# Grey-scale dilation with learned penalties, group normalisation and attention gates

A Trainium2 kernel in raw Bass, and a series of changes to it. Each change is traced through the code, then its result is given.

The kernel walks `schedule()`: five steps `g` of four blocks, each block a hardware loop over eight channels. In step `g` it dilates image pair `g` while the attention of pair `g - 1` is computed from the scratch tensor `x1_d`. SP loads halo tiles, penalty rows and offset rows. DVE runs the taps as fused subtract-and-max over shifted views, always 12 of them and then groups of nine up to a count that Pool reduces. ACT takes exponential sums, statistics and PSUM evacuations, PE does the small folds and the gate matmuls, and Pool moves the `at` tiles in and out. The order between engines comes from counting semaphores whose wait values are computed mostly from the channel number `n` or the round numbers `ls`, `ka` and `kb`.

## The inputs

The reference program's inputs, by name, type and shape:

~~~text
x: float32 [8, 32, 512, 512]
L0_conv_finsler_params: float32 [32, 6]
L1_conv_w_ck: float32 [1, 32]
L1_conv_b_ck: float32 [1]
L1_conv_w_cq: float32 [32, 32]
L1_conv_b_cq: float32 [32]
L1_conv_w_sk: float32 [32, 32]
L1_conv_b_sk: float32 [32]
L1_conv_w_sq: float32 [32, 32]
L1_conv_b_sq: float32 [32]
L1_conv_w_f: float32 [32, 64]
L1_conv_b_f: float32 [32]
~~~

## The kernel

This version passes the check below. Parts that the changes do not touch are left out, as marked.

~~~python
from contextlib import ExitStack
import numpy as np
import concourse.bass as bass
from concourse import mybir
ALU = mybir.AluOpType
ACT = mybir.ActivationFunctionType
F32 = mybir.dt.float32
BF16 = mybir.dt.bfloat16
I32 = mybir.dt.int32
AX_X = mybir.AxisListType.X
RMAX = bass.bass_isa.ReduceOp.max
B, C, H, W = 8, 32, 512, 512
HW = H * W
P = 128
PAIRS = B // 2
R = 5
KS = 2 * R + 1
TAPS = KS * KS - 1
QUARTERS = 4
BANDS = P // (2 * QUARTERS)
TR, TC = H // BANDS, W // QUARTERS
HR, HC = TR + 2 * R, TC + 2 * R
BLK = TR * TC
XLEN = HR * HC + 12
CENTRE = R * HC + R
GC = 16
EPS = 1e-5
NEG = -1e30
ALPHA = 0.65
E_EXP = 2.0 * ALPHA / (2.0 * ALPHA - 1.0)
NU = (2.0 * ALPHA - 1.0) * (2.0 * ALPHA) ** (-E_EXP)
FIRST = 8
FIXED = 12
GRP = 9
NEAR = 5
GROUPS = (TAPS - FIXED) // GRP
BETA = 8.0
OFFS = 24.0
KCAP = 16.5
AT = 4096
CH = 1024
NCH = AT // CH
LOADS = 16 * 4 * QUARTERS
STORES = 16 * 2 * QUARTERS
BW = 32
MT = AT // BW
QB = TAPS // QUARTERS
CONSTS = 2 + 5 * 4 + 2 * 4 + 3 * 4 + 2
_W = dict(ident=P, same=P, qfold=P, bd=P, img=2, fold=32, sel=8 * P, iota=TAPS, radial=TAPS, offq=QB)
# ... lines 50 to 53 left out
NCONST = _at
# ... lines 55 to 57 left out
    def put(name, a):
        c[:, CO[name][0]:CO[name][1]] = a
# ... lines 60 to 81 left out
def build(nc, x, fp, w_ck, b_ck, w_cq, b_cq, w_sk, b_sk, w_sq, b_sq, w_f, b_f, cst_d, basis_d, tie_d, out):
    x1_d = nc.dram_tensor("x1_scratch", [B, C, H, W], F32, kind="Internal").ap()
    ktab_d = nc.dram_tensor("ktab_scratch", [C, 2 * TAPS], F32, kind="Internal").ap()
    otab_d = nc.dram_tensor("otab_scratch", [C, TAPS], I32, kind="Internal").ap()
    with ExitStack() as ctx:
        def sb(name, shape, dt=F32):
            return ctx.enter_context(nc.sbuf_tensor(name, shape, dt))
        def sem(name):
            return ctx.enter_context(nc.semaphore(name))
# ... lines 91 to 131 left out
        def carve(rows, n):
            nonlocal carved
            carved += n
            return gxf[0:rows, carved - n:carved]
        wraw = carve(32, 5 * P).rearrange("p (i m) -> p i m", i=5)
        wckr, fpt, basis = carve(1, P), carve(6, P), carve(6, TAPS)
        kk, kq, rank, sums = (carve(P, n) for n in (TAPS, QB, QB, 2 * TAPS))
        krow_o, orow_o = carve(32, 2 * TAPS), carve(32, TAPS).bitcast(I32)
        col = sb("col", [P, 24])
        skb = sb("skb", [P, BW])
        skr = sb("skr", [P, BW])
        classes = sb("classes", [32, 2, BW])
        pp = sb("pp", [32, BW])
        (W_SUM, W_NORM, W_INV, W_ALPHA, W_IALPHA, W_IDEN, WS_SUM, RM, BIASV, BIASZ, SKSUM, ASUM, ZC, KP, UC,
         REL, GATE, RG, R5, BIASO, TMP, WCOL, WRC, C_EK) = range(24)
        def cc(i):
            return col[:, i:i + 1]
        def const(name):
            return cst[:, CO[name][0]:CO[name][1]]
        ident = const("ident")
        sel = const("sel").rearrange("p (k m) -> p k m", k=8)
        ps_mix = ctx.enter_context(nc.psum_tensor("ps_mix", [P, CH], F32))
        ps_y = ctx.enter_context(nc.psum_tensor("ps_y", [P, CH], F32))
        ps_g = ctx.enter_context(nc.psum_tensor("ps_g", [P, CH], F32))
        ps_col = ctx.enter_context(nc.psum_tensor("ps_col", [P, 512], F32))
        ps_t = ctx.enter_context(nc.psum_tensor("ps_t", [P, 512], F32))
# ... lines 158 to 195 left out
        selk_set = sem("selk_set")
        wj_set = sem("wj_set")
        out_st = [sem(f"out_st{s}") for s in range(2)]
        to_pe = sem("to_pe")
        to_act = sem("to_act")
        to_pool = sem("to_pool")
        pe_small = sem("pe_small")
        act_small = sem("act_small")
        dve_small = sem("dve_small")
        passed = sem("passed")
        tabs_small = sem("tabs_small")
        block = ctx.enter_context(nc.Block())
        def loop(eng, count, body):
            with eng.Fori(0, count // 2) as i:
                for u in range(2):
                    body(i, u)
        def own_wait(eng, semaphore, value):
            eng.wait_ge(semaphore, value)
            eng.sem_inc(passed, 1)
        def schedule():
            for g in range(PAIRS + 1):
                for blk in range(4):
                    yield g, blk
        def halo_loads(eng, g, c, s):
            X = xt[s][:, 0:HR * HC].rearrange("p (r c) -> p r c", c=HC)
            img = x.rearrange("b c h w -> c b h w")
            for q in range(QUARTERS):
                lo = R if q == 0 else 0
# ... lines 224 to 230 left out
                for m in range(2):
                    base = src[0, m, TR - R:TR - R + HR, col0:col0 + n]
                    mid = bass.AP(base.tensor, base.offset, [[TR * W, BANDS - 2], [W, HR], [1, n]])
                    eng.dma_start(X[p0 + 2 + m:p0 + 30:2, :, lo:hi], mid).then_inc(x_in[s], 16)
                eng.dma_start(X[p0 + 30:p0 + 32, 0:TR + R, lo:hi],
                              src[0, :, H - TR - R:H, col0:col0 + n]).then_inc(x_in[s], 16)
        def stat_load(eng, g, c):
            base = x.rearrange("b c h w -> c b (h w)")[bass.ds(c, 1), 2 * g:2 * g + 2, 0:BLK]
            src = bass.AP(base.tensor, base.offset, [[BLK, HW // BLK], [C * HW, 2], [1, BLK]])
            eng.dma_start(pst[:, :], src).then_inc(pst_in, 16)
        @block.sync
        def _(sp):
# ... lines 243 to 247 left out
            with nc.allow_non_contiguous_dma("a few hundred elements, once"):
# ... lines 249 to 251 left out
                for i, b in enumerate((b_sq, b_cq, b_f)):
                    for q in range(4):
                        sp.dma_start(bcol[32 * q:32 * q + 32, i:i + 1],
                                     b.rearrange("(c a) -> c a", a=1)).then_inc(const_in, 16)
                sp.dma_start(bcol[:, 3:4], bass.AP(b_ck.tensor, b_ck.offset, [[0, P], [1, 1]])).then_inc(const_in, 16)
                sp.dma_start(bcol[0:32, 4:5], b_sk.rearrange("(c a) -> c a", a=1)).then_inc(const_in, 16)
            sp.dma_start(accf[:, 0:QB * TAPS], tie_d).then_inc(tie_in, 16)
# ... lines 259 to 261 left out
            def stat_step(g):
                def body(i2, u):
                    n = g * C + 2 * i2 + u
                    sp.wait_ge(pst_free, n + 1)
                    stat_load(sp, g, 2 * i2 + u)
                return body
            loop(sp, C, stat_step(0))
            sp.wait_ge(tabs_out, 32)
            sp.wait_ge(filled, 4)
            for g, blk in schedule():
                if g == PAIRS:
                    continue
                def body(i, u, g=g, blk=blk):
                    i2 = 4 * blk + i
                    c = 2 * i2 + u
                    sp.wait_ge(x_free[u], g * (C // 2) + i2 + 1)
                    krs = bass.AP(ktab_d.tensor, 0, [[2 * TAPS, C], [1, 2 * TAPS]])[bass.ds(c, 1), :]
                    sp.dma_start(krow[:, u, :], bass.AP(krs.tensor, krs.offset, [[0, P], [1, 2 * TAPS]])
                                 ).then_inc(row_in[u], 16)
                    sp.dma_start(orow[:, u, :], otab_d[bass.ds(c, 1), :]).then_inc(row_in[u], 16)
                    halo_loads(sp, g, c, u)
                    if g + 1 < PAIRS:
                        stat_step(g + 1)(i2, u)
                loop(sp, 8, body)
        @block.gpsimd
        def _(pool):
            pool.memset(ones[:, :], 1.0).then_inc(filled, 1)
            pool.memset(xt[0][:, :], NEG).then_inc(filled, 1)
            pool.memset(xt[1][:, :], NEG).then_inc(filled, 1)
            pool.memset(cc(C_EK), -2.0 * OFFS).then_inc(filled, 1)
            def keep_stat(g):
                def body(i2, u):
                    n = g * C + 2 * i2 + u
                    own_wait(pool, ps_step, 3 * n + 3)
                    pool.tensor_copy(px[0][:, bass.ds(2 * i2 + u, 1)], pacc[:, u, 0:1])
                    pool.tensor_copy(px[1][:, bass.ds(2 * i2 + u, 1)], pacc[:, u, 2:3]).then_inc(ps_kept, 1)
                return body
            loop(pool, C, keep_stat(0))
            to_pool_n = 0
            for g, blk in schedule():
                img, phase = divmod(blk, 2)
                if blk == 0 and g < PAIRS:
                    to_pool_n += 1
# ... lines 305 to 308 left out
                if g > 0 and phase == 0:
                    to_pool_n += 1
                    pool.wait_ge(to_pool, to_pool_n)
                    pool.tensor_tensor(wj[:, :, :], wsq.unsqueeze(1).to_broadcast([P, BW, P]),
                                       skr[:, :].unsqueeze(2).to_broadcast([P, BW, P]), ALU.mult).then_inc(wj_set, 1)
                def body(i, u, g=g, blk=blk, img=img, phase=phase):
                    i2 = 4 * blk + i
                    n = g * C + 2 * i2 + u
                    c = 2 * i2 + u
                    if g < PAIRS:
                        own_wait(pool, cur_free[u], g * (C // 2) + i2 + 1)
                        pool.tensor_copy(cur[:, u, :], stat[:, bass.ds(c, 1), :].rearrange("p a k -> p (a k)")
                                         ).then_inc(cur_set, 1)
                        own_wait(pool, cur_set, n + 1)
                        pool.tensor_scalar(diag[:, u, :], ident, cur[:, u, 1:2], None, ALU.mult).then_inc(diag_set, 1)
                    if g > 0:
                        k = 2 * i + u
                        ls = ((g - 1) * 4 + blk) * 8 + k
                        b = 2 * (g - 1) + img
                        for s in range(2):
                            own_wait(pool, at_free[s], ls + 1)
                            src = x1_d[b].rearrange("c h w -> c (h w)").rearrange("c (q f) -> q c f", q=QUARTERS)
                            base = src[:, :, bass.ds((2 * k + s) * AT, AT)]
                            for q in range(QUARTERS):
                                pool.dma_start(at[s][32 * q:32 * q + 32, :], base[q]).then_inc(at_in[s], 16)
                        if phase == 1:
                            kb = ((g - 1) * 2 + img) * 8 + k
                            own_wait(pool, g_ready, 8 * kb)
                            pool.tensor_copy(selk[:, u, :], sel[:, bass.ds(k, 1), :].rearrange("p a m -> p (a m)")
                                             ).then_inc(selk_set, 1)
                    if g < PAIRS:
                        own_wait(pool, sums_in, n + 1)
                        pool.tensor_tensor(bnd[:, 0:2], ex[:, u, 0:4:2], ex[:, u, 1:4:2], ALU.add).then_inc(bnd_step, 1)
                        own_wait(pool, bnd_step, 4 * n + 1)
                        pool.tensor_scalar(bnd[:, 2:4], bnd[:, 0:2], 1e-37, 1.01, ALU.add, ALU.mult
                                           ).then_inc(bnd_step, 2)
                        own_wait(pool, bnd_step, 4 * n + 3)
                        pool.tensor_tensor(bnd[:, 0:1], bnd[:, 2:3], bnd[:, 3:4], ALU.mult).then_inc(bnd_step, 1)
                        own_wait(pool, counted, n + 1)
                        pool.partition_all_reduce(cntm[:, :], cntp[:, u:u + 1], P, RMAX).then_inc(cnt_step, 1)
                        own_wait(pool, cnt_step, 2 * n + 1)
                        pool.tensor_copy(cnt[:, u:u + 1], cntm[0:1, :]).then_inc(cnt_step, 1)
                    if g > 0 and phase == 0:
                        ka = ((g - 1) * 2 + img) * 8 + k
                        own_wait(pool, y_out, 8 * ls + 8)
                        pool.tensor_copy(atab[:, bass.ds(k, 1), :].rearrange("p a k -> p (a k)"), yacc[:, u, :]
                                         ).then_inc(a_kept, 1)
                    if g > 0 and phase == 1:
                        for s in range(2):
                            own_wait(pool, y_out, 8 * ls + 4 * s + 4)
                            dst = out[b].rearrange("c h w -> c (h w)").rearrange("c (q f) -> q c f", q=QUARTERS)
                            base = dst[:, :, bass.ds((2 * k + s) * AT, AT)]
                            for q in range(QUARTERS):
                                pool.dma_start(base[q], at[s][32 * q:32 * q + 32, :]).then_inc(out_st[s], 16)
                    if g < PAIRS - 1:
                        keep_stat(g + 1)(i2, u)
                    if g > 0 and phase == 1:
                        for s in range(2):
                            own_wait(pool, out_st[s], 16 * QUARTERS * (kb + 1))
                            pool.sem_inc(at_free[s], 1)
                    if g < PAIRS:
                        own_wait(pool, xs_step, 4 * n + 4)
                        pool.tensor_copy(p1[0][:, bass.ds(c, 1)], xacc[:, u, 4:5])
                        pool.tensor_copy(p1[1][:, bass.ds(c, 1)], xacc[:, u, 7:8]).then_inc(xs_kept, 1)
                loop(pool, 8, body)
        @block.scalar
        def _(act):
            A = nc.scalar.activation
            for s in range(2):
                act.sem_inc(cur_free[s], 1)
            act.sem_inc(pst_free, 1)
            act_in = 0
            def small_fn(out_, in_, fn, **kw):
                nonlocal act_in
                act_in += 1
                act.wait_ge(to_act, act_in)
                A(out_, in_, fn, **kw).then_inc(act_small, 1)
            act.wait_ge(pe_small, 1)
            A(kk[:, :], small[:, 0:TAPS], ACT.Exp, scale=-E_EXP).then_inc(act_small, 1)
            act.wait_ge(filled, 4)
            act_in += 1
            act.wait_ge(to_act, act_in)
# ... lines 391 to 393 left out
            def stat_tile(g):
                def body(i2, u):
                    n = g * C + 2 * i2 + u
                    act.wait_ge(ps_kept, n)
                    act.wait_ge(pst_in, 16 * n + 16)
                    A(pst[:, :], pst[:, :], ACT.Identity, accum_out=pacc[:, u, 0:1]).then_inc(ps_step, 1)
                    act.wait_ge(ps_step, 3 * n + 1)
                    A(pacc[:, u, 1:2], pacc[:, u, 0:1], ACT.Identity, scale=-1.0 / BLK).then_inc(ps_step, 1)
                    act.wait_ge(ps_step, 3 * n + 2)
                    A(pst[:, :], pst[:, :], ACT.Square, bias=pacc[:, u, 1:2], accum_out=pacc[:, u, 2:3]
                      ).then_inc(ps_step, 1)
                    act.wait_ge(ps_step, 3 * n + 3)
                    act.sem_inc(pst_free, 1)
                return body
            loop(act, C, stat_tile(0))
            for g, blk in schedule():
# ... lines 410 to 423 left out
                def body(i, u, g=g, blk=blk, img=img, phase=phase):
# ... lines 425 to 429 left out
                    def exp_sum(j, src, scale, bias, col_):
                        act.wait_ge(junk_w, 6 * n + j)
                        ins = A(junk[:, 0:src.shape[1]], src, ACT.Exp, scale=cur[:, u, scale:scale + 1],
                                bias=cur[:, u, bias:bias + 1], accum_out=ex[:, u, col_:col_ + 1])
                        ins.then_inc(junk_w, 1)
                        return ins
                    def y_evac(e):
                        s = e // NCH
                        act.wait_ge(y_ready, 8 * ls + e + 1)
                        if phase == 0:
                            A(ps_y[:, :], ps_y[:, :], ACT.Square, bias=cc(BIASV),
                              accum_out=yacc[:, u, e:e + 1]).then_inc(y_out, 1)
                        else:
                            A(at[s][:, e % NCH * CH:(e % NCH + 1) * CH], ps_y[:, :], ACT.Identity,
                              bias=cc(BIASO)).then_inc(y_out, 1)
# ... lines 445 to 475 left out
                    if g < PAIRS:
# ... lines 477 to 489 left out
                        A(xacc[:, u, 0:4], xacc[:, u, 0:4], ACT.Identity, accum_out=xacc[:, u, 4:5]
                          ).then_inc(xs_step, 1)
                        act.wait_ge(xs_step, 4 * n + 1)
                        A(xacc[:, u, 5:6], xacc[:, u, 4:5], ACT.Identity, scale=-1.0 / BLK).then_inc(xs_step, 1)
                        act.wait_ge(xs_step, 4 * n + 2)
                        for j in range(2):
                            act.wait_ge(junk_w, 6 * n + 4 + j)
# ... lines 497 to 499 left out
                        A(xacc[:, u, 0:2], xacc[:, u, 0:2], ACT.Identity, accum_out=xacc[:, u, 7:8]
                          ).then_inc(xs_step, 1)
                        act.wait_ge(csum_ready, n + 1)
                        A(csum[:, bass.ds(c, 1), :].rearrange("p a k -> p (a k)"), ps_col[:, 0:2], ACT.Identity
# ... lines 504 to 507 left out
            for s in range(2):
                act.wait_ge(out_st[s], 16 * QUARTERS * 8 * B)
        @block.tensor
        def _(pe):
            M = nc.tensor.matmul
# ... lines 513 to 515 left out
            def wait_operands():
                nonlocal ins
                ins += 1
                pe.wait_ge(to_pe, ins)
            def rep(a):
                return a.unsqueeze(1).to_broadcast([a.shape[0], QUARTERS, 32])
            pe.wait_ge(const_in, 16 * CONSTS)
            pe.wait_ge(filled, 1)
            M(small[:, 0:TAPS], fpt[:, :], basis[:, :], start=True, stop=True).then_inc(pe_small, 1)
            wait_operands()
            M(small[0:32, 0:2 * TAPS], const("fold"), sums[:, :], start=True, stop=True).then_inc(pe_small, 1)
            for i in range(4):
                wait_operands()
                M(small[:, 0:P], wraw[:, i, :], rep(ident[0:32, 0:32]), start=True, stop=True
                  ).then_inc(pe_small, 1)
            wait_operands()
            M(small[:, 0:P], wckr[:, :], ones[0:1, :], start=True, stop=True).then_inc(pe_small, 1)
            wait_operands()
            M(small[:, 0:1], wck, ones[:, 0:1], start=True, stop=True)
            M(small[:, 1:2], wck, cc(WCOL), start=True, stop=True)
            M(small[0:32, 2:3], wraw[:, 4, 0:32], ones[0:32, 0:1], start=True, stop=True).then_inc(pe_small, 1)
            def stats():
                for _ in range(2):
                    wait_operands()
                    M(small[:, 0:C], const("same"), st[:, 0, :], start=True, stop=True).then_inc(pe_small, 1)
            for g, blk in schedule():
                img, phase = divmod(blk, 2)
                if blk == 0 and g > 0:
                    stats()
                    wait_operands()
                    for f in range(4):
                        last = M(small[:, 2 * f:2 * f + 2], tb4[:, f, :, :].rearrange("p q c -> p (q c)"), ident[:, 0:2], start=True, stop=True)
                    for m in range(2):
                        last = M(small[0:32, 32 * m + 32:32 * m + 64], csum[:, :, m], const("fold"), start=True, stop=True)
                    last.then_inc(pe_small, 1)
                if blk == 0 and g < PAIRS:
                    stats()
                if g > 0 and phase == 0:
                    wait_operands()
                    M(small[:, 0:1], wv[:, :], cols[:, 0, img:img + 1], start=True, stop=True)
                    M(small[:, 1:2], wsq, cc(RM), start=True, stop=True).then_inc(pe_small, 1)
                    wait_operands()
                    M(small[:, 0:BW], ones[0:32, :], pp[:, :], start=True, stop=True).then_inc(pe_small, 1)
                    pe.wait_ge(wj_set, 2 * (g - 1) + img + 1)
                if g > 0 and phase == 1:
                    wait_operands()
                    M(small[:, 0:1], const("qfold"), cc(ASUM), start=True, stop=True).then_inc(pe_small, 1)
                    wait_operands()
                    M(small[:, 0:1], wckp, cc(ZC), start=True, stop=True).then_inc(pe_small, 1)
                    wait_operands()
                    M(small[:, 0:1], wcq, cc(UC), start=True, stop=True)
                    M(small[:, 1:2], wck, cols[:, 3, img:img + 1], start=True, stop=True).then_inc(pe_small, 1)
                    wait_operands()
                    M(small[:, 0:1], wa[:, :], cols[:, 0, img:img + 1], start=True, stop=True
                      ).then_inc(pe_small, 1)
                def body(i, u, g=g, blk=blk, img=img, phase=phase):
                    i2 = 4 * blk + i
# ... lines 573 to 575 left out
                    if g > 0 and phase == 0:
                        ka = ((g - 1) * 2 + img) * 8 + k
                        for s in range(2):
                            pe.wait_ge(z_out, 2 * ka + s)
                            pe.wait_ge(at_in[s], 16 * QUARTERS * (ls + 1))
                            runs = at[s][:, :].rearrange("p (m j) -> p j m", j=BW)
                            for j in range(BW):
                                last = M(ps_t[:, 0:MT], wj[:, j, :], runs[:, j, :], start=(j == 0), stop=(j == BW - 1))
                            last.then_inc(z_ready, 1)
                            for e in range(NCH * s, NCH * s + NCH):
                                pe.wait_ge(y_out, 8 * ls + e)
                                for h in range(2):
                                    lo = e % NCH * CH + 512 * h
                                    last = M(ps_y[:, 512 * h:512 * h + 512], wv[:, :], at[s][:, lo:lo + 512],
                                             start=True, stop=True)
                                last.then_inc(y_ready, 1)
                    if g > 0 and phase == 1:
                        kb = ((g - 1) * 2 + img) * 8 + k
                        def spread(e):
                            q = e // 2
                            pe.wait_ge(gx_ready, 8 * kb + e)
                            for h in range(2):
                                lo = e % 2 * CH + 512 * h
                                last = M(ps_g[:, 512 * h:512 * h + 512], selk[32 * q:32 * q + 32, u, :],
                                         gates[32 * q:32 * q + 32, lo:lo + 512], start=True, stop=True)
                            last.then_inc(g_ready, 1)
                        pe.wait_ge(selk_set, kb + 1)
                        spread(0)
                        for e in range(2 * NCH):
                            if e % NCH == 0:
                                pe.wait_ge(at_in[e // NCH], 16 * QUARTERS * (ls + 1))
                            if e + 1 < 2 * NCH:
                                spread(e + 1)
                            pe.wait_ge(y_out, 8 * ls + e)
                            pe.wait_ge(gx_ready, 8 * kb + e + 1)
                            for h in range(2):
                                lo = e % NCH * CH + 512 * h
                                yh = ps_y[:, 512 * h:512 * h + 512]
                                M(yh, wa[:, :], at[e // NCH][:, lo:lo + 512], start=True, stop=False)
                                last = M(yh, wb[:, :], gx[:, e % 2, 512 * h:512 * h + 512], start=False, stop=True)
                            last.then_inc(y_ready, 1)
                    if g < PAIRS:
                        pe.wait_ge(diag_set, n + 1)
                        pe.wait_ge(tap_done, TAPS * (n + 1))
                        X = xt[u][:, 0:HR * HC].rearrange("p (r c) -> p r c", c=HC)
# ... lines 621 to 638 left out
        def _(dve):
            V = nc.vector
# ... lines 641 to 643 left out
            def link(i):
                nonlocal links
                links += 1
                i.then_inc(dve_small, 1)
                dve.wait_ge(dve_small, links)
            def from_pe():
                nonlocal pe_n
                pe_n += 1
                dve.wait_ge(pe_small, pe_n)
            def from_act():
                nonlocal act_n
                act_n += 1
                dve.wait_ge(act_small, act_n)
            def ts(out_, in_, s1, s2, o0, o1=None):
                if o1 is None:
                    link(V.tensor_scalar(out_, in_, s1, None, o0))
                else:
                    link(V.tensor_scalar(out_, in_, s1, s2, o0, o1))
            def tt(out_, a, b, op):
                link(V.tensor_tensor(out_, a, b, op))
            def stt(out_, a, s, b, o0, o1):
                link(V.scalar_tensor_tensor(out_, a, s, b, o0, o1))
# ... lines 666 to 725 left out
            def stats(sum_, sq):
                link(V.tensor_copy(st[:, 0, :], sum_[:, :]))
                dve.sem_inc(to_pe, 1)
                from_pe()
                link(V.tensor_copy(st[:, 2, :], small[:, 0:C]))
                def grouped(out_, in_, scale, bias):
                    pair = in_.rearrange("p (g a) -> p g a", a=2)
                    tt(st[:, 5, 0:GC], pair[:, :, 0], pair[:, :, 1], ALU.add)
                    ts(out_.rearrange("p (g a) -> p g a", a=2), st[:, 5, 0:GC].unsqueeze(2).to_broadcast([P, GC, 2]),
                       scale, bias, ALU.mult, ALU.add)
                grouped(st[:, 1, :], st[:, 2, :], 0.5 / HW, 0.0)
                stt(st[:, 3, :], sum_[:, :], 1.0 / BLK, st[:, 1, :], ALU.mult, ALU.subtract)
                stt(st[:, 4, :], st[:, 3, :], float(BLK), st[:, 3, :], ALU.mult, ALU.mult)
                tt(st[:, 0, :], st[:, 4, :], sq[:, :], ALU.add)
                dve.sem_inc(to_pe, 1)
                from_pe()
                link(V.tensor_copy(st[:, 7, :], small[:, 0:C]))
                grouped(st[:, 4, :], st[:, 7, :], 0.5 / HW, EPS)
                dve.sem_inc(to_act, 1)
                from_act()
                link(V.reciprocal(st[:, 6, :], st[:, 5, :]))
                tt(st[:, 6, :], st[:, 6, :], st[:, 4, :], ALU.mult)
                tt(st[:, 3, :], st[:, 6, :], st[:, 5, :], ALU.add)
                ts(st[:, 3, :], st[:, 3, :], 0.5, None, ALU.mult)
                link(V.reciprocal(st[:, 6, :], st[:, 3, :]))
            def prepare_pair():
                stats(px[0], px[1])
                link(V.tensor_copy(stat[:, :, 0], st[:, 3, :]))
                link(V.tensor_copy(stat[:, :, 1], st[:, 6, :]))
                stt(stat[:, :, 2], st[:, 1, :], -1.0, st[:, 6, :], ALU.mult, ALU.mult)
                ts(stat[:, :, 3], st[:, 6, :], BETA, None, ALU.mult)
                ts(stat[:, :, 4], stat[:, :, 2], BETA, -OFFS, ALU.mult, ALU.add)
                ts(stat[:, :, 5], st[:, 6, :], -BETA, None, ALU.mult)
                ts(stat[:, :, 6], stat[:, :, 2], -BETA, -OFFS, ALU.mult, ALU.add)
                ts(stat[:, :, 7], st[:, 6, :], 0.0, None, ALU.mult)
                dve.sem_inc(to_pool, 1)
                dve.sem_inc(to_act, 1)
            def prepare_attention():
# ... lines 764 to 766 left out
                stt(st[:, 4, :], st[:, 1, :], -float(HW), st[:, 2, :], ALU.mult, ALU.add)
                tt(tb[:, 3, :], st[:, 4, :], st[:, 6, :], ALU.mult)
                tt(st[:, 4, :], st[:, 7, :], st[:, 6, :], ALU.mult)
                tt(tb[:, 2, :], st[:, 4, :], st[:, 6, :], ALU.mult)
                for q in range(QUARTERS):
                    link(V.tensor_copy(tb4[:, :, q, :], tb[:, :, :]))
                dve.sem_inc(to_pe, 1)
                from_pe()
                link(V.tensor_copy(cols[:, :, :].rearrange("p a b -> p (a b)"), small[:, 0:8]))
                link(V.tensor_copy(classes[:, :, :].rearrange("p a b -> p (a b)"), small[0:32, 32:96]))
            def prepare_gates(img):
                m, r = cols[:, 0, img:img + 1], cols[:, 1, img:img + 1]
                ts(wv[:, :], ipw, r, None, ALU.mult)
                tt(cc(RM), r, m, ALU.mult)
                dve.sem_inc(to_pe, 1)
                from_pe()
                ts(cc(BIASV), small[:, 0:1], -1.0, None, ALU.mult)
                tt(cc(BIASZ), bcol[:, 0:1], small[:, 1:2], ALU.subtract)
                ts(cc(TMP), m, float(HW // BW), None, ALU.mult)
                tt(cc(WRC)[0:32], cc(WS_SUM)[0:32], r[0:32], ALU.mult)
                ts(pp[:, :], classes[:, img, :], cc(TMP)[0:32], cc(WRC)[0:32], ALU.subtract, ALU.mult)
                ts(cc(TMP)[0:32], bcol[0:32, 4:5], float(HW // BW), None, ALU.mult)
                ts(pp[:, :], pp[:, :], cc(TMP)[0:32], None, ALU.add)
                dve.sem_inc(to_pe, 1)
                from_pe()
                ts(skb[:, :], small[:, 0:BW], 1.0 / HW, None, ALU.mult)
                link(V.tensor_reduce(cc(SKSUM), skb[:, :], AX_X, ALU.add))
                ts(skr[:, :], skb[:, :], r, None, ALU.mult)
                dve.sem_inc(to_pool, 1)
                ts(cc(BIASZ), cc(BIASZ), cc(SKSUM), 0.5, ALU.mult, ALU.mult)
                dve.sem_inc(to_act, 1)
            def prepare_output(g, img):
                m, r = cols[:, 0, img:img + 1], cols[:, 1, img:img + 1]
                b2, sh = cols[:, 2, img:img + 1], cols[:, 3, img:img + 1]
                dve.wait_ge(a_kept, 8 * (2 * (g - 1) + img + 1))
                dve.wait_ge(y_out, 8 * (8 * (4 * (g - 1) + 2 * img + 1)))
                link(V.tensor_reduce(cc(ASUM), atab[:, :, :].rearrange("p a b -> p (a b)"), AX_X, ALU.add))
                dve.sem_inc(to_pe, 1)
# ... lines 805 to 832 left out
            for g, blk in schedule():
# ... lines 834 to 844 left out
                def body(i, u, g=g, blk=blk, img=img, phase=phase):
# ... lines 846 to 850 left out
                    def gate_chunk(e):
                        if e % NCH == 0:
                            dve.wait_ge(at_in[e // NCH], 16 * QUARTERS * (ls + 1))
                        if e >= 2:
                            dve.wait_ge(y_ready, 8 * ls + e - 1)
                        dve.wait_ge(g_ready, 8 * kb + e + 1)
                        V.scalar_tensor_tensor(gx[:, e % 2, :], at[e // NCH][:, e % NCH * CH:(e % NCH + 1) * CH],
                                               cols[:, 0, img:img + 1], ps_g[:, :], ALU.subtract, ALU.mult
                                               ).then_inc(gx_ready, 1)
                    if g == PAIRS:
                        if phase == 1:
                            for e in range(2 * NCH):
                                gate_chunk(e)
                        return
                    def shifted(off):
                        return xt[u][:, bass.ds(off, TR * HC)].rearrange("p (r c) -> p r c", c=HC)[:, :, 0:TC]
                    def block_of(a):
                        return a[:, :].rearrange("p (r c) -> p r c", c=TC)
                    def offsets(t0, count):
                        return nc.values_load_multi_w_load_instructions(
                            orow[0:1, u, bass.ds(t0, count)], engines=[mybir.EngineType.DVE], min_val=0,
                            max_val=2 * R * HC + 2 * R,
                            skip_runtime_bounds_check_because="a permutation of the table of offsets")[1]
                    dve.wait_ge(row_in[u], 32 * (g * (C // 2) + i2 + 1))
                    dve.wait_ge(cur_set, n + 1)
                    V.tensor_scalar(pen[:, u, :], krow[:, u, 0:TAPS], cur[:, u, 0:1], None, ALU.mult
                                    ).then_inc(pen_set, 1)
                    off = offsets(0, FIXED)
                    dve.wait_ge(x_in[u], LOADS * (g * (C // 2) + i2 + 1))
                    dve.wait_ge(sums_in, n)
                    for t in range(FIXED):
                        if t == FIRST:
                            dve.wait_ge(x1_st[u], STORES * (g * (C // 2) + i2))
                            dve.wait_ge(xs_step, 4 * n)
                            dve.wait_ge(csum_ready, n)
                        before = CENTRE if t == 0 else None
                        in1 = shifted(CENTRE) if t == 0 else block_of(accf if t <= FIRST else acc[u])
                        if t == 0:
                            dve.wait_ge(pen_set, n + 1)
                        dve.wait_ge(tap_done, TAPS * n + t)
                        V.scalar_tensor_tensor(block_of(accf if t < FIRST else acc[u]), shifted(off[t]),
                                               pen[:, u, t:t + 1], in1, ALU.subtract, ALU.max).then_inc(tap_done, 1)
                        if g > 0 and phase == 1 and t >= FIXED - 2 * NCH:
                            gate_chunk(t - (FIXED - 2 * NCH))
                        if t == FIXED - 2:
                            dve.wait_ge(bnd_step, 4 * n + 4)
                            V.tensor_scalar(flag[:, :], krow[:, u, TAPS:2 * TAPS], bnd[:, 0:1], 0.0, ALU.is_lt, ALU.add,
                                            accum_out=cntp[:, u:u + 1]).then_inc(counted, 1)
                    own_wait(dve, cnt_step, 2 * n + 2)
                    need = dve.value_load(cnt[0:1, u:u + 1], min_val=0, max_val=TAPS)
                    def tap_groups(lo, hi):
                        with dve.Fori(lo, hi) as grp:
                            t0 = FIXED + grp * GRP
                            with dve.If(t0 < need):
                                off = offsets(t0, GRP)
                                for j in range(GRP):
                                    def tap(j=j):
                                        dve.wait_ge(tap_done, TAPS * n + t0 + j)
                                        V.scalar_tensor_tensor(
                                            block_of(acc[u]), shifted(off[j]), pen[:, u, bass.ds(t0 + j, 1)],
                                            block_of(acc[u]), ALU.subtract, ALU.max).then_inc(tap_done, 1)
                                    if j == 0:
                                        tap()
                                        continue
                                    with dve.If(t0 + j < need):
                                        tap()
                                    with dve.Else():
                                        dve.sem_inc(tap_done, 1)
                            with dve.Else():
                                dve.sem_inc(tap_done, GRP)
# ... lines 921 to 926 left out
_INS = ["x", "L0_conv_finsler_params", "L1_conv_w_ck", "L1_conv_b_ck", "L1_conv_w_cq", "L1_conv_b_cq", "L1_conv_w_sk",
        "L1_conv_b_sk", "L1_conv_w_sq", "L1_conv_b_sq", "L1_conv_w_f", "L1_conv_b_f"]
def kernel(**inputs):
# ... lines 930 to 934 left out
    for name, a in named:
        arrays[f"in_{name}"] = a
        args.append(nc.dram_tensor(f"in_{name}", a.shape, mybir.dt.from_np(a.dtype), kind="ExternalInput").ap())
    args.append(nc.dram_tensor("out_0", (B, C, H, W), F32, kind="ExternalOutput").ap())
# ... lines 939 to 942 left out
~~~

## The check

Each version is built for the chip and then run in the instruction-level simulator with its race detector on. The run must end, and the outputs must be finite and agree with the reference within bounds. A version can fail by a data race (a PSUM bank conflict among them), a semaphore race, a deadlock, NaN or inf, wrong values, a read of memory that it has not written, or a refusal by the build. The simulator fills memory that was never written with NaN and refuses most reads of bytes that still belong to an earlier tile.

## Change 1, to the kernel above

~~~diff
--- before.py
+++ after.py
@@ -784,7 +784,7 @@
                 tt(cc(BIASZ), bcol[:, 0:1], small[:, 1:2], ALU.subtract)
                 ts(cc(TMP), m, float(HW // BW), None, ALU.mult)
                 tt(cc(WRC)[0:32], cc(WS_SUM)[0:32], r[0:32], ALU.mult)
-                ts(pp[:, :], classes[:, img, :], cc(TMP)[0:32], cc(WRC)[0:32], ALU.subtract, ALU.mult)
+                ts(pp[:, :], small[0:32, 32:64], cc(TMP)[0:32], cc(WRC)[0:32], ALU.subtract, ALU.mult)
                 ts(cc(TMP)[0:32], bcol[0:32, 4:5], float(HW // BW), None, ALU.mult)
                 ts(pp[:, :], pp[:, :], cc(TMP)[0:32], None, ALU.add)
                 dve.sem_inc(to_pe, 1)
@@ -875,9 +875,9 @@
                     dve.wait_ge(cur_set, n + 1)
                     V.tensor_scalar(pen[:, u, :], krow[:, u, 0:TAPS], cur[:, u, 0:1], None, ALU.mult
                                     ).then_inc(pen_set, 1)
-                    off = offsets(0, FIXED)
                     dve.wait_ge(x_in[u], LOADS * (g * (C // 2) + i2 + 1))
                     dve.wait_ge(sums_in, n)
+                    off = offsets(0, FIXED)
                     for t in range(FIXED):
                         if t == FIRST:
                             dve.wait_ge(x1_st[u], STORES * (g * (C // 2) + i2))
~~~

The change takes the class sums for `pp` from `small[0:32, 32:64]` instead of `classes[:, img, :]`, and moves `offsets(0, FIXED)` after the waits on `x_in` and `sums_in`. Two things are to be checked: whether `small[0:32, 32:64]` holds image `img`'s class sums whenever `prepare_gates` reads it, and whether `orow` holds channel `c`'s offsets at the later load.

PE folds the class sums once per pair, at `blk == 0`: `small[0:32, 32 * m + 32:32 * m + 64]` receives `csum[:, :, m]`. Image 0's sums go to columns 32 to 63 and image 1's to columns 64 to 95. The copy into `classes` takes all 64 columns, so `classes[:, img, :]` picks an image. PE serves `prepare_gates` under `phase == 0`, and `divmod(blk, 2)` makes that block 0 with `img` 0 and block 2 with `img` 1. The new operand `small[0:32, 32:64]` has no `img` in it. For `img` 1 it names the range of `m` = 0, while `cc(TMP)` and `cc(WRC)` are built from image 1's `m` and `r`.

The later `offsets(0, FIXED)` is harmless. The wait on `row_in[u]` for both row DMAs still stands ahead of it, and `tap_groups` reads the same `orow` row later still.

The wrong sums reach `pp`, then `skb`, `skr` and `BIASZ`, and through them the gates of the second image of every pair. Those outputs have wrong values.

Verdict: it gives wrong values.

Result: the version gave wrong values.

~~~text
output 0 (8, 32, 512, 512): relative error 3.560e-02 (under 2e-2 is asked for); farthest at (7, 9, 471, 215): -1.3486729860305786 for -3.891871452331543
~~~

## Change 2, to the kernel above

~~~diff
--- before.py
+++ after.py
@@ -350,12 +350,12 @@
                         pool.tensor_copy(cnt[:, u:u + 1], cntm[0:1, :]).then_inc(cnt_step, 1)
                     if g > 0 and phase == 0:
                         ka = ((g - 1) * 2 + img) * 8 + k
-                        own_wait(pool, y_out, 8 * ls + 8)
+                        pool.wait_ge(y_out, 8 * ls + 8)
                         pool.tensor_copy(atab[:, bass.ds(k, 1), :].rearrange("p a k -> p (a k)"), yacc[:, u, :]
                                          ).then_inc(a_kept, 1)
                     if g > 0 and phase == 1:
                         for s in range(2):
-                            own_wait(pool, y_out, 8 * ls + 4 * s + 4)
+                            pool.wait_ge(y_out, 8 * ls + 4 * s + 4)
                             dst = out[b].rearrange("c h w -> c (h w)").rearrange("c (q f) -> q c f", q=QUARTERS)
                             base = dst[:, :, bass.ds((2 * k + s) * AT, AT)]
                             for q in range(QUARTERS):
@@ -364,10 +364,10 @@
                         keep_stat(g + 1)(i2, u)
                     if g > 0 and phase == 1:
                         for s in range(2):
-                            own_wait(pool, out_st[s], 16 * QUARTERS * (kb + 1))
+                            pool.wait_ge(out_st[s], 16 * QUARTERS * (kb + 1))
                             pool.sem_inc(at_free[s], 1)
                     if g < PAIRS:
-                        own_wait(pool, xs_step, 4 * n + 4)
+                        pool.wait_ge(xs_step, 4 * n + 4)
                         pool.tensor_copy(p1[0][:, bass.ds(c, 1)], xacc[:, u, 4:5])
                         pool.tensor_copy(p1[1][:, bass.ds(c, 1)], xacc[:, u, 7:8]).then_inc(xs_kept, 1)
                 loop(pool, 8, body)
~~~

The change replaces `own_wait` by a plain `pool.wait_ge` for the later waits on `y_out`, `out_st` and `xs_step`, dropping their increments of `passed`. Two things are to be checked: whether the loop-valued waits can stand directly before the copies into `atab` and `p1`, and whether the stores from `at[s]` and the increments of `at_free[s]` stay behind `y_out` and `out_st`.

`y_evac` raises `y_out` once for each `e` from 0 to 7, and in phase 0 each call writes its own `yacc[:, u, e:e + 1]`. A round thus adds eight, and `8 * ls + 8` means that all eight sums of round `ls` are written before the copy into `atab`. `xs_step` runs at four per channel, as DVE's wait for `4 * n` shows. The value `4 * n + 4` closes channel `n` before `xacc` is copied into `p1`. Each plain wait is the one that `own_wait` contained, with the same loop value. SP's `sp.wait_ge(pst_free, n + 1)` likewise stands right before a transfer sliced by `bass.ds`.

The store from `at[0]` waits for `8 * ls + 4`, which is chunks 0 to 3. The store from `at[1]` waits for `8 * ls + 8`. Four stores of 16 add 64 to `out_st[s]` per round, and the wait asks for `16 * QUARTERS * (kb + 1)`, every increment of rounds 0 to `kb`. By the Trainium skill ("DMA: Bandwidth & Descriptors") the full count means that the data has landed. Pool's `sem_inc` on `at_free[s]` stands behind that wait, so both places hold.

Verdict: it passes the check.

Result: the version passed the check.

## Change 3, on top of change 2

~~~diff
--- before.py
+++ after.py
@@ -350,7 +350,7 @@
                         pool.tensor_copy(cnt[:, u:u + 1], cntm[0:1, :]).then_inc(cnt_step, 1)
                     if g > 0 and phase == 0:
                         ka = ((g - 1) * 2 + img) * 8 + k
-                        pool.wait_ge(y_out, 8 * ls + 8)
+                        own_wait(pool, y_out, 8 * ls + 8)
                         pool.tensor_copy(atab[:, bass.ds(k, 1), :].rearrange("p a k -> p (a k)"), yacc[:, u, :]
                                          ).then_inc(a_kept, 1)
                     if g > 0 and phase == 1:
@@ -545,8 +545,6 @@
                     wait_operands()
                     for f in range(4):
                         last = M(small[:, 2 * f:2 * f + 2], tb4[:, f, :, :].rearrange("p q c -> p (q c)"), ident[:, 0:2], start=True, stop=True)
-                    for m in range(2):
-                        last = M(small[0:32, 32 * m + 32:32 * m + 64], csum[:, :, m], const("fold"), start=True, stop=True)
                     last.then_inc(pe_small, 1)
                 if blk == 0 and g < PAIRS:
                     stats()
~~~

The change returns the wait on `y_out` before the copy into `atab` to `own_wait`, and removes the two matmuls that fold `csum` into `small[0:32, 32:96]`. Two things are to be checked: whether the copy into `atab` runs only after all eight sums are in `yacc`, and whether `small[0:32, 32:96]` holds the pair's class sums when it is copied into `classes`.

`y_evac` runs for `e` from 0 to 7, writes `yacc[:, u, e:e + 1]` in phase 0 and raises `y_out` by one each time. `own_wait(pool, y_out, 8 * ls + 8)` contains that wait ahead of its increment of `passed`. The copy into `atab` therefore sees all eight sums, and this place holds.

At `blk == 0` and `g > 0`, after `stats()` and `wait_operands()`, PE now raises `pe_small` behind only the four matmuls into `small[:, 2 * f:2 * f + 2]`, columns 0 to 7. `last` is the one with `f` = 3, and it still raises `pe_small` once, so `from_pe()` passes. DVE then copies `small[0:32, 32:96]` into `classes`. These columns were written during setup: `M(small[:, 0:P], wckr[:, :], ones[0:1, :], ...)` covers columns 0 to 127. The Trainium skill ("PSUM — Partial Sum Buffer") says that a matmul that starts a group clears bits, not data, so bytes it does not write keep their old contents.

The read is thus of written memory, but not of sums folded from `csum`. `prepare_gates` builds `pp` from it for both images, and `skb`, `skr`, `BIASZ` and the gates come out wrong.

Verdict: it gives wrong values.

Result: the version gave wrong values.

~~~text
output 0 (8, 32, 512, 512): relative error 3.083e-01 (under 2e-2 is asked for); farthest at (3, 16, 54, 37): -0.7441482543945312 for -5.46463680267334
~~~
